# A change to a kernel

A Trainium2 kernel in raw Bass. Each change is traced through the code before it is run; then its result is given, and at the end why.

## The inputs

The reference program's inputs, by name, type and shape:

~~~text
x: float32 [10000, 128]
adj: float32 [10000, 10000]
L0_gnn_item_feat: float32 [10000, 128]
L0_gnn_W_item: float32 [128, 128]
L0_gnn_b_item: float32 [128]
L0_gnn_W_user: float32 [128, 128]
L0_gnn_b_user: float32 [128]
L1_gnn_W: float32 [128, 128]
L1_gnn_a: float32 [256, 1]
~~~

## The kernel

This version passes the check below. Parts that the changes do not touch are left out, as marked.

~~~python
from contextlib import ExitStack
import concourse.bass as bass
from concourse import mybir
ALU = mybir.AluOpType
ACT = mybir.ActivationFunctionType
F32 = mybir.dt.float32
U8 = mybir.dt.uint8
U32 = mybir.dt.uint32
AX_X = mybir.AxisListType.X
P = 128
D = 128
Q = 32
A = P // Q
IB = 512
TPB = IB // P
SB = 2 * IB
SPC = 8
LN_EPS = 1e-5
SLOPE = 0.2
F_CAP = 75.0
LEAST = 1e-37
LOWEST = -3.0e38
def resnorm_two_graph_layers(nc, x, adj, item, w_item, b_item, w_user, b_user, w_att, a_att, out):
    N = x.shape[0]
    NB = N // IB
    TAIL = N - NB * IB
    TG = -(-TAIL // Q)
    TW = TG * Q
    STEPS = -(-N // P)
    WIN = STEPS * Q
    BASE = [0, WIN, 2 * WIN, N - WIN]
    DUP = 3 * WIN - BASE[3]
    NC = -(-STEPS // SPC)
    LS = STEPS - (NC - 1) * SPC
    NP = NB * IB + IB
    HC = NC // 2
    RAW = 5
    HG = IB // Q // 2
    PW = 2 * SPC * Q
    UPB = NC
    HALVES = 2 * NC
    NK = (NB + 1) // 2
    KW = IB + TAIL
    TZ = D + 2
    OD = D + 1
    SG = 4
    SGROUPS = -(-STEPS // SG)
    S1 = 64
    WB = IB // 4
    assert NC % 2 == 0 and NB % 2 == 1 and UPB % RAW == 0 and 0 < DUP < P and TG > HG and NK == NC
    assert TAIL == 2 * P + 16 and S1 % SG == 0 and BASE[3] + S1 * Q <= NB * IB
    def steps_of(c):
        return SPC if c < NC - 1 else LS
    with ExitStack() as ctx:
        def sb(name, shape, dt=F32):
            return ctx.enter_context(nc.sbuf_tensor(name, shape, dt))
        def sem(name):
            return ctx.enter_context(nc.semaphore(name))
        mask_dram = nc.dram_tensor("mask_scratch", [NB + 1, P, NC * WB], U32, kind="Internal").ap()
        x1_dram = nc.dram_tensor("x1_scratch", [NP, D], F32, kind="Internal").ap()
        t_dram = nc.dram_tensor("t_scratch", [1, NP], F32, kind="Internal").ap()
        s_dram = nc.dram_tensor("s_scratch", [1, NP], F32, kind="Internal").ap()
# ... lines 63 to 80 left out
        area_p = sb("area_p", [P, 2 * NC * SB // 4])
        packed_in = area_p[:, :].bitcast(U32).rearrange("p (b c w) -> p b c w", b=2, c=NC)
        item_in = area_p[:, 0:3 * SPC * D].rearrange("p (b s d) -> p b s d", b=3, d=D)
        item_t = area_p[:, 3 * SPC * D:5 * SPC * D].rearrange("p (b w) -> p b w", b=2)
        area_s = sb("area_s", [P, 4, IB])
        x_in = area_s[:, 0, :].rearrange("p (t d) -> p t d", d=D)
        x_t, yz = area_s[:, 1, :], area_s[:, 2, :]
        x1_rows = area_s[:, 3, :].rearrange("p (t d) -> p t d", d=D)
        o_out = area_s[:, 0:2, :].rearrange("p b (t d) -> p (b t) d", d=D)
        bit_of = sb("bit_of", [P, SPC], U32)
        bit_inv = sb("bit_inv", [P, STEPS])
        table_warm = sb("table_warm", [P, 3])
        z_right = sb("z_right", [P, TZ])
        ident = z_right[:, 0:P]
        ones = sb("ones", [P, P])
        drop_last = sb("drop_last", [P, P])
        w_in = sb("w_in", [P, 3, D])
        w_t = sb("w_t", [P, 3, D])
        a_cols = sb("a_cols", [P, 2])
        w_ts = sb("w_ts", [P, 2])
        w_fin = sb("w_fin", [P, OD])
        b_item_row = sb("b_item_row", [P, D])
        b_user_col = sb("b_user_col", [P, 1])
        eps_col = sb("eps_col", [P, 1])
        x1_acc = sb("x1_acc", [P, IB])
        x_mean = sb("x_mean", [P, P])
        wh_mean = sb("wh_mean", [P, D])
        ts_col = sb("ts_col", [P, 2, TPB])
        ts_row = sb("ts_row", [2 * TPB, P])
        t_max = sb("t_max", [P, NB + 2])
        t_part = sb("t_part", [P, 1])
        t_top = sb("t_top", [1, 1])
        shift = sb("shift", [P, 4])
        t_blocks = sb("t_blocks", [P, 3 * Q])
        t_cols = sb("t_cols", [P, 3 * Q])
        a_col = sb("a_col", [P, STEPS])
        ab_col = sb("ab_col", [P, STEPS])
        c_col = sb("c_col", [P, STEPS])
        den = sb("den", [P, 4, 2 * TPB])
        stats = sb("stats", [P, 2 * TPB, 6])
        mv = sb("mv", [P, 2 * TPB, 2])
        std_o = sb("std_o", [P, 2 * TPB])
        rstd_o = sb("rstd_o", [P, 2 * TPB])
        mean_r = sb("mean_r", [P, 2 * TPB])
        banks = [ctx.enter_context(nc.psum_tensor(f"bank{i}", [P, IB], F32)) for i in range(8)]
        acc1 = banks[0:2]
        ps_x, ps_z, ps_tst = banks[2], banks[3:5], banks[5]
        item_banks = (banks[4:6], (banks[1], banks[3]))
        h_banks = banks[6:8]
        ps_weights = banks[2]
        ps_setup = banks[6:8]
        acc2 = (banks[0:2], banks[2:4])
        ps_out = banks[4:7]
        ps_top = banks[7]
        ps_last = banks[4:8]
        w_item_loaded = sem("w_item_loaded")
        w_item_turned = sem("w_item_turned")
        w_item_turned_sb = sem("w_item_turned_sb")
        weights_loaded = sem("weights_loaded")
        constants_made = sem("constants_made")
        weights_turned = sem("weights_turned")
        weights_turned_sb = sem("weights_turned_sb")
        wa_product = sem("wa_product")
        wa_sb = sem("wa_sb")
        setup_products = sem("setup_products")
        z_right_made = sem("z_right_made")
        item_loaded = [sem(f"item_loaded{i}") for i in range(3)]
        item_turned = sem("item_turned")
        item_turned_sb = sem("item_turned_sb")
        h_product = sem("h_product")
        h_ready = sem("h_ready")
        h_cleared = sem("h_cleared")
        adj_loaded = [sem(f"adj_loaded{i}") for i in range(RAW)]
        first_loaded = [[sem(f"first_loaded{i}{u}") for u in range(2)] for i in range(2)]
        half_turned = sem("half_turned")
        chunk_contracted = sem("chunk_contracted")
        mask_made = sem("mask_made")
        packed_to_4 = sem("packed_to_4")
        packed_to_2 = sem("packed_to_2")
        packed_to_1 = sem("packed_to_1")
        masks_stored = [sem("masks_stored0"), sem("masks_stored1")]
        x_loaded = sem("x_loaded")
        x_turned = sem("x_turned")
        x_turned_sb = sem("x_turned_sb")
        relu_done = sem("relu_done")
        residual_added = sem("residual_added")
        z_rows_ready = sem("z_rows_ready")
        norm1_stats = sem("norm1_stats")
        norm1_moments = sem("norm1_moments")
        norm1_deviations = sem("norm1_deviations")
        norm1_reciprocals = sem("norm1_reciprocals")
        scores_made = sem("scores_made")
        scores_turned = sem("scores_turned")
        scores_sb = sem("scores_sb")
        t_max_taken = sem("t_max_taken")
        x1_rows_ready = sem("x1_rows_ready")
        x1_summed = sem("x1_summed")
        x1_stored_dram = sem("x1_stored_dram")
        t_stored_dram = sem("t_stored_dram")
        s_stored_dram = sem("s_stored_dram")
        top_partial = sem("top_partial")
        top_turned = sem("top_turned")
        top_found = sem("top_found")
        top_broadcast = sem("top_broadcast")
        shifts_made = sem("shifts_made")
        t_loaded = [sem("t_loaded0"), sem("t_loaded1")]
        t_cols_made = sem("t_cols_made")
        columns_made = sem("columns_made")
        ab_made = sem("ab_made")
        awh_loaded = [sem("awh_loaded0"), sem("awh_loaded1"), sem("awh_loaded2")]
        right_ready = sem("right_ready")
        s_loaded = [sem("s_loaded0"), sem("s_loaded1")]
        s_capped = sem("s_capped")
        f_ready = sem("f_ready")
        x1_sum_product = sem("x1_sum_product")
        x1_mean_made = sem("x1_mean_made")
        wh_mean_product = sem("wh_mean_product")
        wh_mean_ready = sem("wh_mean_ready")
        mask_loaded = [sem("mask_loaded0"), sem("mask_loaded1")]
        mask_unpacked = sem("mask_unpacked")
        weights_made = sem("weights_made")
        step_contracted = sem("step_contracted")
        sums_sb = sem("sums_sb")
        out_product = sem("out_product")
        den_sb = sem("den_sb")
        den_steps = sem("den_steps")
        quotients = sem("quotients")
        exp_done = sem("exp_done")
        elu_done = sem("elu_done")
        x1_loaded = sem("x1_loaded")
        residual2_added = sem("residual2_added")
        norm2_stats = sem("norm2_stats")
        norm2_moments = sem("norm2_moments")
        norm2_deviations = sem("norm2_deviations")
        norm2_steps = sem("norm2_steps")
        rows_ready = sem("rows_ready")
        rows_stored = sem("rows_stored")
        pair_product = sem("pair_product")
        pair_den = sem("pair_den")
# ... lines 220 to 227 left out
        def blocks(eng, body):
            body(0, 0, IB, True)
            body(1, 1, IB, False)
            body(2, 0, IB, False)
            with eng.Fori(3, NB - 1, 2) as k:
                body(k, 1, IB, False)
                body(k + 1, 0, IB, False)
            body(NB, 1, TW, False)
        def super_blocks(eng, body):
            body(0, 0, SB, True)
            body(1, 1, SB, False)
            with eng.Fori(1, NK // 2 - 1) as half:
                body(2 * half, 0, SB, False)
                body(2 * half + 1, 1, SB, False)
            body(NK - 2, 0, SB, False)
            body(NK - 1, 1, KW, False)
        def is_first(k):
            return isinstance(k, int) and k == 0
        def tiles_of(width):
            return [(t, min(P, width - t * P)) for t in range(-(-width // P))]
        def last_pairs():
            tiles = tiles_of(KW)
            return [(g, tiles[2 * g:2 * g + 2]) for g in range(-(-len(tiles) // 2))]
        def load_adjacency(eng, k, u, width, quarters):
            pair, half, slot = u // 2, u % 2, u % RAW
            cols = PW if pair < HC - 1 else (SPC + LS) * Q
            if u >= RAW:
                v = u - RAW
# ... lines 256 to 259 left out
            for a in quarters:
                lo = BASE[a] + pair * PW
                if half == 0 or width == IB:
                    src = adj[bass.ds(k * IB + half * HG * Q, HG * Q), lo:lo + cols].rearrange("(g i) w -> i g w", i=Q)
                    dst = raw[a * Q:(a + 1) * Q, slot, :, 0:cols]
                else:
                    rows = TAIL - HG * Q
                    src = adj[N - rows:N, lo:lo + cols]
                    dst = raw[a * Q:a * Q + rows, slot, 0, 0:cols]
                eng.dma_start(dst, src).then_inc(adj_loaded[slot], 16)
        def load_first(eng, part, quarters):
            for u in range(2):
                for a in quarters:
                    lo = BASE[a] + part * SPC * Q
                    src = adj[u * HG * Q:(u + 1) * HG * Q, lo:lo + SPC * Q].rearrange("(g i) w -> i g w", i=Q)
                    eng.dma_start(raw[a * Q:(a + 1) * Q, u, :, part * SPC * Q:(part + 1) * SPC * Q], src).then_inc(first_loaded[part][u], 16)
        def load_item(eng, c, quarters):
            if c >= 3:
                eng.wait_ge(item_turned, c - 2)
            for a in quarters:
                rows = item[BASE[a] + c * SPC * Q:BASE[a] + (c * SPC + steps_of(c)) * Q, :]
                eng.dma_start(item_in[a * Q:(a + 1) * Q, c % 3, 0:steps_of(c), :],
                              rows.rearrange("(s j) d -> j s d", j=Q)).then_inc(item_loaded[c % 3], 16)
        @block.sync
        def _(sp):
# ... lines 285 to 287 left out
            def load_x(k, width):
                if not is_first(k):
                    sp.wait_ge(x_turned, k)
                if width == IB:
                    rows = x[bass.ds(k * IB, IB), :].rearrange("(t p) d -> p t d", p=P)
                    for t in (0, TPB // 2):
                        sp.dma_start(x_in[:, t:t + TPB // 2, :], rows[:, t:t + TPB // 2, :]).then_inc(x_loaded, 16)
                else:
                    full = TAIL // P
                    sp.dma_start(x_in[:, 0:full, :], x[NB * IB:NB * IB + full * P, :].rearrange("(t p) d -> p t d", p=P)).then_inc(x_loaded, 16)
                    sp.dma_start(x_in[0:TAIL - full * P, full, :], x[NB * IB + full * P:N, :]).then_inc(x_loaded, 16)
# ... lines 299 to 319 left out
            def block_loads(k, par, width, first):
                if first:
                    return
                load_x(k, width)
                for u in range(UPB):
                    load_adjacency(sp, k, u, width, (0, 1))
            blocks(sp, block_loads)
            def load_mask(k, par):
                for half in range(2):
                    src = mask_dram[bass.ds(2 * k + half, 1), :, :].rearrange("o p (c w) -> (o p) c w", w=WB)
                    sp.dma_start(packed_in[:, par, :, half * WB:(half + 1) * WB], src).then_inc(mask_loaded[par], 16)
            def load_x1(k):
                if not is_first(k):
                    sp.wait_ge(residual2_added, k)
                sp.dma_start(x1_in.rearrange("p (t d) -> p t d", d=D),
                             x1_dram[bass.ds(k * SB, SB), :].rearrange("(t p) d -> p t d", p=P)).then_inc(x1_loaded, 16)
            def load_t(part):
                lo, hi = (0, S1) if part == 0 else (S1, STEPS)
                for a in range(A):
                    src = t_dram[:, BASE[a] + lo * Q:BASE[a] + hi * Q].rearrange("o (s j) -> (o s) j", j=Q)
                    if part == 0:
                        src = src.rearrange("(b s) j -> s b j", s=Q)
                        dst = t_blocks[a * Q:(a + 1) * Q, 0:S1].rearrange("p (b j) -> p b j", j=Q)
                    else:
                        dst = t_blocks[a * Q:a * Q + hi - lo, S1:S1 + Q]
                    sp.dma_start(dst, src).then_inc(t_loaded[part], 16)
            def load_right(part):
                lo, hi = ((0, S1 // 2), (S1 // 2, S1), (S1, STEPS))[part]
                for a in range(A):
                    rows = x1_dram[BASE[a] + lo * Q:BASE[a] + hi * Q, :]
                    sp.dma_start(awh[a * Q:(a + 1) * Q, lo:hi, :], rows.rearrange("(s j) d -> j s d", j=Q)).then_inc(awh_loaded[part], 16)
            last = NB * HALVES
            sp.wait_ge(h_ready, NC)
            for half in range(2):
                sp.wait_ge(masks_stored[half], 16 * 4)
            load_mask(0, 0)
            load_mask(1, 1)
            sp.wait_ge(x1_stored_dram, 16 * NB)
            sp.wait_ge(half_turned, last + 2 * 6)
            load_right(0)
            sp.wait_ge(t_stored_dram, 16 * NB)
            sp.wait_ge(s_stored_dram, 16 * NB)
            load_t(0)
            sp.wait_ge(half_turned, last + 2 * 8)
            sp.dma_start(f_row[:, 0:SB], s_dram[:, 0:SB].to_broadcast([P, SB])).then_inc(s_loaded[0], 16)
            load_right(1)
            sp.wait_ge(chunk_contracted, NC * (NB + 1))
            load_x1(0)
            sp.wait_ge(t_stored_dram, 16 * (NB + 1))
            load_t(1)
            sp.wait_ge(x1_stored_dram, 16 * (NB + 1))
            load_right(2)
            sp.wait_ge(half_turned, last + HALVES)
            sp.wait_ge(s_stored_dram, 16 * (NB + 1))
            sp.dma_start(f_row[:, SB:NP], s_dram[:, SB:NP].to_broadcast([P, NP - SB])).then_inc(s_loaded[1], 16)
            for half in range(2):
                sp.wait_ge(masks_stored[half], 16 * (NB + 1))
            def layer2(k, par, width, first):
                if not (isinstance(k, int) and k >= NK - 1):
                    if not (isinstance(k, int) and k >= NK - 2):
                        sp.wait_ge(mask_unpacked, (k + 1) * NC)
                        load_mask(k + 2, par)
                    load_x1(k + 1)
            super_blocks(sp, layer2)
            sp.wait_ge(pair_rows_dve, 1)
            lo = (NK - 1) * SB
            sp.dma_start(out[lo:lo + 4 * P, :].rearrange("(t p) d -> p t d", p=P), o_out[:, 0:4, :]).then_inc(rows_stored, 16)
        @block.gpsimd
        def _(pool):
            nc.gpsimd.memset(ones[:, :], 1.0).then_inc(constants_made, 1)
            nc.gpsimd.memset(ident, 0.0).then_inc(constants_made, 1)
            pool.wait_ge(constants_made, 2)
            nc.gpsimd.affine_select(out=ident, in_=ident, compare_op=ALU.not_equal, fill=1.0, base=0,
                                    pattern=[[-1, P]], channel_multiplier=1).then_inc(constants_made, 1)
            for n in range(SPC):
                bit = 1 << (SPC - 1 - n)
                nc.gpsimd.memset(bit_of.bitcast(U8)[:, 4 * n:4 * n + 4], bit)
                last = nc.gpsimd.memset(bit_inv[:, n:STEPS:SPC], 1.0 / bit)
            last.then_inc(constants_made, 1)
            nc.gpsimd.memset(eps_col[:, :], LN_EPS)
            nc.gpsimd.memset(x1_acc[:, :], 0.0)
            nc.gpsimd.memset(t_blocks[:, :], 0.0)
            nc.gpsimd.memset(t_max[:, :], LOWEST).then_inc(constants_made, 1)
            pool.wait_ge(constants_made, 4)
            nc.gpsimd.affine_select(out=drop_last[:, :], in_=ident, compare_op=ALU.not_equal, fill=-1.0, base=1 - P,
                                    pattern=[[0, P]], channel_multiplier=1).then_inc(constants_made, 1)
            pool.wait_ge(constants_made, 6)
            nc.gpsimd.affine_select(out=drop_last[:, :], in_=drop_last[:, :], compare_op=ALU.not_equal, fill=0.0, base=2 - 2 * P,
                                    pattern=[[1, P]], channel_multiplier=1).then_inc(constants_made, 1)
            whole = DUP // Q
            pool.wait_ge(constants_made, 7)
            nc.gpsimd.memset(bit_inv[3 * Q:P, 0:whole], 0.0).then_inc(constants_made, 1)
            pool.wait_ge(constants_made, 8)
            nc.gpsimd.memset(bit_inv[3 * Q:3 * Q + DUP % Q, whole:whole + 1], 0.0).then_inc(constants_made, 1)
            pool.wait_ge(constants_made, 9)
            pool.wait_ge(h_ready, 1)
            nc.gpsimd.memset(h[3 * Q:P, 0:whole, :], 0.0).then_inc(h_cleared, 1)
            pool.wait_ge(h_cleared, 1)
            nc.gpsimd.memset(h[3 * Q:3 * Q + DUP % Q, whole:whole + 1, :], 0.0).then_inc(h_cleared, 1)
        @block.tensor
        def _(pe):
            def item_transposes(c):
                pe.wait_ge(item_loaded[c % 3], 16 * A * (c // 3 + 1))
                if c >= 2:
                    pe.wait_ge(item_turned_sb, c - 1)
                for s in range(steps_of(c)):
                    mm = nc.tensor.transpose(item_banks[c % 2][s // 4][:, (s % 4) * P:(s % 4 + 1) * P], item_in[:, c % 3, s, :], ident)
                mm.then_inc(item_turned, 1)
            def h_products(c):
                pe.wait_ge(item_turned_sb, c + 1)
                if c >= 1:
                    pe.wait_ge(h_ready, c)
                for s in range(steps_of(c)):
                    mm = nc.tensor.matmul(h_banks[s // 4][:, (s % 4) * D:(s % 4 + 1) * D],
                                          item_t[:, c % 2, s * P:(s + 1) * P], w_t[:, 0, :], start=True, stop=True)
                mm.then_inc(h_product, 1)
            pe.wait_ge(constants_made, 3)
            pe.wait_ge(w_item_loaded, 16 * 2)
            nc.tensor.transpose(ps_weights[:, 0:D], w_in[:, 0, :], ident).then_inc(w_item_turned, 1)
            item_transposes(0)
            item_transposes(1)
            pe.wait_ge(w_item_turned_sb, 1)
            h_products(0)
            item_transposes(2)
            h_products(1)
            def z_rows(k, width):
                pe.wait_ge(residual_added, k + 1)
                if is_first(k):
                    pe.wait_ge(z_right_made, 1)
                else:
                    pe.wait_ge(x1_rows_ready, k)
                for t, m in tiles_of(width):
                    mm = nc.tensor.matmul(ps_z[t // 2][0:m, (t % 2) * TZ:(t % 2 + 1) * TZ], yz[:, t * P:t * P + m], z_right[:, :],
                                          start=True, stop=True)
                mm.then_inc(z_rows_ready, 1)
            def scores_back(k):
                pe.wait_ge(scores_made, k + 1)
                if not is_first(k):
                    pe.wait_ge(scores_sb, k)
                nc.tensor.transpose(ps_tst[0:2 * TPB, 0:P], ts_col[:, :, :].rearrange("p o t -> p (o t)"), ident).then_inc(scores_turned, 1)
            def contract(k, par, width, first):
                live = width if width == IB else TAIL
                def x_transposes():
                    pe.wait_ge(x_loaded, 32 * (k + 1))
                    if not first:
                        pe.wait_ge(x_turned_sb, k)
                    for t, m in (tiles_of(width) if width == IB else tiles_of(TAIL)):
                        mm = nc.tensor.transpose(ps_x[:, t * P:t * P + m], x_in[0:m, t, :], z_right[0:m, 0:m])
                    mm.then_inc(x_turned, 1)
                if not first:
                    x_transposes()
                for c in range(NC):
                    if first:
                        pe.wait_ge(h_ready, c + 1)
                    if first and c == 0:
                        pe.wait_ge(h_cleared, 2)
                    if first and c == 2:
                        pe.wait_ge(weights_loaded, 16 * 5)
                        for n in (1, 2):
                            mm = nc.tensor.transpose(ps_weights[:, n * D:(n + 1) * D], w_in[:, n, :], ident)
                        mm.then_inc(weights_turned, 1)
                    if first and c == 3:
                        pe.wait_ge(weights_turned_sb, 1)
                        nc.tensor.matmul(ps_weights[:, 3 * D:3 * D + 2], w_t[:, 2, :], a_cols[:, :], start=True, stop=True).then_inc(wa_product, 1)
                    if first and c == 4:
                        pe.wait_ge(wa_sb, 1)
                        x_transposes()
                    pe.wait_ge(half_turned, k * HALVES + 2 * c + 2)
                    if c == 0 and not (isinstance(k, int) and k < 2):
                        pe.wait_ge(relu_done, k - 1)
                    if c == (6 if first else 4):
                        pe.wait_ge(x_turned_sb, k + 1)
                        nc.tensor.matmul(acc1[par][:, 0:live], w_t[:, 1, :], x_t[:, 0:live], start=False, stop=False)
                    for s in range(steps_of(c)):
                        mm = nc.tensor.matmul(acc1[par][:, 0:live], h[:, c * SPC + s, :],
                                              adj_t[:, c % 2, s * width:s * width + live],
                                              start=(c == 0 and s == 0), stop=(c == NC - 1 and s == LS - 1))
                    mm.then_inc(chunk_contracted, 1)
                    if first:
                        if c + 3 < NC:
                            item_transposes(c + 3)
                        if c + 2 < NC:
                            h_products(c + 2)
                        if c == NC - 1:
                            pe.wait_ge(constants_made, 7)
                            nc.tensor.matmul(ps_setup[0][:, 0:2], ones[:, :], w_ts[:, :], start=True, stop=True)
                            nc.tensor.matmul(ps_setup[1][:, 0:D], drop_last[:, :], w_in[:, 2, :], start=True, stop=True).then_inc(setup_products, 1)
                    if not first:
                        if c == 2:
                            z_rows(k - 1, IB)
                        if c == 7:
                            scores_back(k - 1)
            blocks(pe, contract)
            z_rows(NB, TAIL)
            pe.wait_ge(top_partial, 1)
            nc.tensor.transpose(ps_top[0:1, 0:P], t_part[:, :], ident).then_inc(top_turned, 1)
            pe.wait_ge(top_found, 1)
            nc.tensor.matmul(ps_top[:, P:P + 1], ones[0:1, :], t_top[0:1, 0:1], start=True, stop=True).then_inc(top_broadcast, 1)
            scores_back(NB)
            def out_products(k, width):
                pe.wait_ge(sums_sb, 2 * (k + 1))
                if not is_first(k):
                    pe.wait_ge(quotients, k)
                for t, m in tiles_of(width):
                    mm = nc.tensor.matmul(ps_out[t // 3][0:m, (t % 3) * OD:(t % 3 + 1) * OD], sums[:, t * P:t * P + m], w_fin[:, :],
                                          start=True, stop=True)
                mm.then_inc(out_product, 1)
            def layer2(k, par, width, first):
                if not (isinstance(k, int) and k < 2):
                    pe.wait_ge(sums_sb, 2 * (k - 1))
                for b in range(STEPS):
                    if first and b % SG == 0:
                        pe.wait_ge(right_ready, b // SG + 1)
                    pe.wait_ge(weights_made, k * STEPS + b + 1)
                    slot = b % SPC
                    nc.tensor.matmul(acc2[par][0][:, 0:IB], awh[:, b, :], prob[:, slot, 0:IB], start=b == 0, stop=b == STEPS - 1)
                    nc.tensor.matmul(acc2[par][1][:, 0:width - IB], awh[:, b, :], prob[:, slot, IB:width],
                                     start=b == 0, stop=b == STEPS - 1).then_inc(step_contracted, 1)
                    if b == 6 and not first:
                        out_products(k - 1, SB)
                    if first and b == 40:
                        pe.wait_ge(x1_summed, NB + 1)
                        for t in range(TPB):
                            mm = nc.tensor.matmul(ps_top[:, 0:P], x1_acc[:, t * P:(t + 1) * P], ones[:, :],
                                                  start=t == 0, stop=t == TPB - 1)
                        mm.then_inc(x1_sum_product, 1)
                    if first and b == 48:
                        pe.wait_ge(x1_mean_made, 1)
                        nc.tensor.matmul(ps_top[:, 2 * P:2 * P + D], x_mean[:, :], w_in[:, 2, :], start=True, stop=True).then_inc(wh_mean_product, 1)
            super_blocks(pe, layer2)
            pe.wait_ge(quotients, NK - 1)
            for g, tiles in last_pairs():
                pe.wait_ge(sums_sb, 2 * NK - 1 if g < 2 else 2 * NK)
                for t, m in tiles:
                    mm = nc.tensor.matmul(ps_last[g][0:m, (t % 2) * OD:(t % 2 + 1) * OD], sums[:, t * P:t * P + m], w_fin[:, :],
                                          start=True, stop=True)
                mm.then_inc(pair_product, 1)
        @block.vector
        def _(dve):
            dve.wait_ge(w_item_turned, 1)
            nc.vector.tensor_copy(w_t[:, 0, :], ps_weights[:, 0:D]).then_inc(w_item_turned_sb, 1)
            for c in range(3):
                dve.wait_ge(item_turned, c + 1)
                if c == 2:
                    dve.wait_ge(h_product, 1)
                nc.vector.tensor_copy(item_t[:, c % 2, 0:IB], item_banks[c % 2][0][:, :])
                nc.vector.tensor_copy(item_t[:, c % 2, IB:2 * IB], item_banks[c % 2][1][:, :]).then_inc(item_turned_sb, 1)
            def half_transposed(k, c, half, width):
                u = 2 * (c // 2) + half
                steps = steps_of(c)
                groups = HG if half == 0 or width == IB else TG - HG
                if is_first(k) and c < 2:
                    dve.wait_ge(first_loaded[c][u], 16 * A)
                elif c % 2 == 0:
                    apart = 1 if u % RAW < 2 else 0
                    dve.wait_ge(adj_loaded[u % RAW], (k * (UPB // RAW) + u // RAW + 1 - apart) * (16 * A))
                if half == 0 and not (is_first(k) and c < 2):
                    dve.wait_ge(chunk_contracted, k * NC + c - 1)
                    dve.wait_ge(mask_made, k * NC + c - 1)
                dst = adj_t[:, c % 2, 0:steps * width].rearrange("p (s g i) -> p s g i", s=steps, i=Q)[:, :, half * HG:half * HG + groups, :]
                src = raw[:, u % RAW, 0:groups, (c % 2) * SPC * Q:((c % 2) * SPC + steps) * Q].rearrange("p g (s i) -> p s g i", i=Q)
                nc.vector.transpose(dst, src).then_inc(half_turned, 1)
            def residual(k, width):
                dve.wait_ge(relu_done, k + 1)
                nc.vector.tensor_tensor(yz[:, 0:width], yz[:, 0:width], x_t[:, 0:width], ALU.add).then_inc(residual_added, 1)
            def z_of(t):
                return ps_z[t // 2], (t % 2) * TZ
            def row_stats1(k, width):
                dve.wait_ge(z_rows_ready, k + 1)
                tiles = tiles_of(width)
                for t, m in tiles:
                    bank, at = z_of(t)
                    last = nc.vector.bn_stats(stats[0:m, t, :], bank[0:m, at:at + D])
                last.then_inc(norm1_stats, 1)
                dve.wait_ge(norm1_stats, k + 1)
                nc.vector.nop(nofuse=True)
                for t, m in tiles:
                    last = nc.vector.bn_aggr(mv[0:m, t, :], stats[0:m, t, :])
                last.then_inc(norm1_moments, 1)
            def scores(k, width):
                nt = len(tiles_of(width))
                dve.wait_ge(norm1_deviations, k + 1)
                nc.vector.reciprocal(rstd_o[:, 0:nt], std_o[:, 0:nt]).then_inc(norm1_reciprocals, 1)
                dve.wait_ge(norm1_reciprocals, k + 1)
                if not is_first(k):
                    dve.wait_ge(scores_turned, k)
                for q in range(-(-nt // 2)):
                    m = min(2, nt - 2 * q)
                    last = nc.vector.tensor_tensor(ts_col[:, :, 2 * q:2 * q + m].rearrange("p o t -> p t o"),
                                                   ps_z[q][:, 0:m * TZ].rearrange("p (t d) -> p t d", d=TZ)[:, :, D:TZ],
                                                   rstd_o[:, 2 * q:2 * q + m, None].to_broadcast([P, m, 2]), ALU.mult)
                last.then_inc(scores_made, 1)
                dve.wait_ge(scores_made, k + 1)
                if width == IB:
                    nc.vector.reduce_max(t_max[:, bass.ds(k, 1)], ts_col[:, 0, :], AX_X).then_inc(t_max_taken, 1)
                else:
                    nc.vector.reduce_max(t_max[:, NB:NB + 1], ts_col[:, 0, 0:2], AX_X)
                    nc.vector.tensor_copy(t_max[0:TAIL - 2 * P, NB + 1:NB + 2], ts_col[0:TAIL - 2 * P, 0, 2:3]).then_inc(t_max_taken, 1)
            def normed(k, width):
                if not is_first(k):
                    dve.wait_ge(x1_stored_dram, 16 * k)
                    dve.wait_ge(x1_summed, k)
                for t, m in tiles_of(width):
                    bank, at = z_of(t)
                    last = nc.vector.tensor_scalar(x1_rows[0:m, t, :], bank[0:m, at:at + D], mv[0:m, t, 0:1],
                                                   rstd_o[0:m, t:t + 1], ALU.subtract, ALU.mult)
                last.then_inc(x1_rows_ready, 1)
            def summed(k, width):
                dve.wait_ge(x1_rows_ready, k + 1)
                if width == IB:
                    nc.vector.tensor_tensor(x1_acc[:, :], x1_acc[:, :], x1_rows.rearrange("p t d -> p (t d)"), ALU.add).then_inc(x1_summed, 1)
                else:
                    dve.wait_ge(x1_summed, k)
                    nc.vector.tensor_tensor(x1_acc[:, 0:2 * D], x1_acc[:, 0:2 * D], x1_rows[:, 0:2, :].rearrange("p t d -> p (t d)"), ALU.add)
                    live = TAIL - 2 * P
                    nc.vector.tensor_tensor(x1_acc[0:live, 2 * D:3 * D], x1_acc[0:live, 2 * D:3 * D], x1_rows[0:live, 2, :], ALU.add).then_inc(x1_summed, 1)
            packs = packing[:, :].rearrange("p (s w) -> p s w", w=WB)
            def pack1(k, c, width):
                dve.wait_ge(mask_made, k * NC + c + 1)
                w = width // 4
                m = mask_out[:, c % 2, 0:SPC * width].bitcast(U32).rearrange("p (s w) -> p s w", s=SPC)
                nc.vector.scalar_tensor_tensor(out=packs[:, 0:4, 0:w], in0=m[:, 0:4, :], scalar=4, in1=m[:, 4:8, :],
                                               op0=ALU.logical_shift_left, op1=ALU.bitwise_or).then_inc(packed_to_4, 1)
            def pack2(k, c, width):
                dve.wait_ge(packed_to_4, k * NC + c + 1)
                w = width // 4
                nc.vector.scalar_tensor_tensor(out=packs[:, 4:6, 0:w], in0=packs[:, 0:2, 0:w], scalar=2, in1=packs[:, 2:4, 0:w],
                                               op0=ALU.logical_shift_left, op1=ALU.bitwise_or).then_inc(packed_to_2, 1)
            def pack3(k, c, width):
                dve.wait_ge(packed_to_2, k * NC + c + 1)
                if c % HC == 0 and not is_first(k):
                    dve.wait_ge(masks_stored[c // HC], 16 * k)
                w = width // 4
                at = (c % HC) * WB
                nc.vector.scalar_tensor_tensor(out=packed[:, c // HC, at:at + w], in0=packs[:, 4, 0:w], scalar=1,
                                               in1=packs[:, 5, 0:w], op0=ALU.logical_shift_left, op1=ALU.bitwise_or).then_inc(packed_to_1, 1)
            def h_added(c):
                n = steps_of(c)
                dve.wait_ge(h_product, c + 1)
                for q in range(-(-n // 4)):
                    m = min(4, n - 4 * q)
                    last = nc.vector.tensor_tensor(h[:, c * SPC + 4 * q:c * SPC + 4 * q + m, :],
                                                   h_banks[q][:, 0:m * D].rearrange("p (s d) -> p s d", d=D),
                                                   b_item_row[:, None, :].to_broadcast([P, m, D]), ALU.add)
                last.then_inc(h_ready, 1)
            def transposes(k, par, width, first):
                for c in range(NC):
                    one = (k, c - 1, width) if c >= 1 else (k - 1, NC - 1, IB)
                    two = (k, c - 2, width) if c >= 2 else (k - 1, NC + c - 2, IB)
                    if first and c < 2:
                        h_added(c)
                    half_transposed(k, c, 0, width)
                    if not first or c >= 2:
                        pack2(*two)
                    half_transposed(k, c, 1, width)
                    if not first or c >= 2:
                        pack3(*two)
                    if not first or c >= 1:
                        pack1(*one)
                    if first and c == 3:
                        dve.wait_ge(weights_turned, 1)
                        nc.vector.tensor_copy(w_t[:, 1:3, :].rearrange("p n d -> p (n d)"), ps_weights[:, D:3 * D]).then_inc(weights_turned_sb, 1)
                    if first and c == 4:
                        dve.wait_ge(wa_product, 1)
                        nc.vector.tensor_copy(w_ts[:, :], ps_weights[:, 3 * D:3 * D + 2]).then_inc(wa_sb, 1)
                    if first and c >= 2:
                        h_added(c)
                    if isinstance(k, int) and k == 1 and c == 1:
                        dve.wait_ge(setup_products, 1)
                        nc.vector.scalar_tensor_tensor(out=z_right[:, D:TZ], in0=ps_setup[0][:, 0:2], scalar=-1.0 / D, in1=w_ts[:, :],
                                                       op0=ALU.mult, op1=ALU.add)
                        nc.vector.tensor_copy(w_fin[:, 0:D], ps_setup[1][:, 0:D])
                        nc.vector.tensor_copy(w_fin[:, D:OD], ident[:, P - 1:P]).then_inc(z_right_made, 1)
                    if not first:
                        if c == 2:
                            residual(k - 1, IB)
                        if c == 4:
                            row_stats1(k - 1, IB)
                        if c == 5:
                            scores(k - 1, IB)
                            normed(k - 1, IB)
                        if c == 6:
                            summed(k - 1, IB)
            blocks(dve, transposes)
            residual(NB, TAIL)
            pack2(NB, NC - 2, TW)
            pack3(NB, NC - 2, TW)
            row_stats1(NB, TAIL)
            scores(NB, TAIL)
            dve.wait_ge(t_max_taken, NB + 1)
            nc.vector.reduce_max(t_part[:, :], t_max[:, :], AX_X).then_inc(top_partial, 1)
            pack1(NB, NC - 1, TW)
            dve.wait_ge(top_turned, 1)
            nc.vector.reduce_max(t_top[:, :], ps_top[0:1, 0:P], AX_X).then_inc(top_found, 1)
            pack2(NB, NC - 1, TW)
            dve.wait_ge(t_loaded[0], 16 * A)
            nc.vector.transpose(t_cols[:, 0:S1], t_blocks[:, 0:S1]).then_inc(t_cols_made, 1)
            dve.wait_ge(top_broadcast, 1)
            top = ps_top[:, P:P + 1]
            nc.vector.tensor_scalar(shift[:, 2:3], top, -1.0, F_CAP / (1.0 - SLOPE), ALU.mult, ALU.add)
            nc.vector.tensor_scalar(shift[:, 0:1], top, -1.0, None, ALU.mult)
            nc.vector.tensor_scalar(shift[:, 1:2], top, 1.0 - SLOPE, None, ALU.mult).then_inc(shifts_made, 1)
            def capped(k):
                dve.wait_ge(s_loaded[0 if is_first(k) else 1], 16)
                mine = f_row[:, 0:SB] if is_first(k) else f_row[:, bass.ds(k * SB, SB)]
                nc.vector.tensor_scalar(mine, mine, shift[:, 2:3], None, ALU.min).then_inc(s_capped, 1)
            def ab_columns(part):
                lo, hi = (0, S1) if part == 0 else (S1, STEPS)
                dve.wait_ge(columns_made, part + 1)
                nc.vector.tensor_tensor(ab_col[:, lo:hi], a_col[:, lo:hi], bit_inv[:, lo:hi], ALU.mult).then_inc(ab_made, 1)
            dve.wait_ge(shifts_made, 1)
            capped(0)
            dve.wait_ge(constants_made, 9)
            ab_columns(0)
            normed(NB, TAIL)
            pack3(NB, NC - 1, TW)
            summed(NB, TAIL)
            def unpack(k, par, width, c):
                w = width // 4
                n = steps_of(c)
                if c == 0:
                    dve.wait_ge(mask_loaded[par], (k + 1) * 16 if par == 1 else (k + 2) * 16)
                if is_first(k) and c == 0:
                    dve.wait_ge(chunk_contracted, NC * (NB + 1))
                if not (is_first(k) and c < 2):
                    dve.wait_ge(weights_made, k * STEPS + ((c - 1) * SPC if c > 0 else -LS))
                nc.vector.tensor_tensor(unpacked[:, c % 2, 0:n, 0:w], packed_in[:, par, c, None, 0:w].to_broadcast([P, n, w]),
                                        bit_of[:, 0:n, None].to_broadcast([P, n, w]), ALU.bitwise_and).then_inc(mask_unpacked, 1)
            def quotient(k, width):
# ... lines 749 to 756 left out
                if is_first(k):
                    dve.wait_ge(wh_mean_ready, 1)
                else:
                    dve.wait_ge(rows_ready, k)
                for t, m in tiles_of(width):
# ... lines 762 to 784 left out
            def scales2(k, width):
                nt = len(tiles_of(width))
                dve.wait_ge(norm2_deviations, k + 1)
                nc.vector.reciprocal(rstd_o[:, 0:nt], std_o[:, 0:nt]).then_inc(norm2_steps, 1)
                dve.wait_ge(norm2_steps, 2 * k + 1)
                nc.vector.scalar_tensor_tensor(out=mean_r[:, 0:nt], in0=mv[:, 0:nt, 0:1].rearrange("p t o -> p (t o)"), scalar=-1.0,
                                               in1=rstd_o[:, 0:nt], op0=ALU.mult, op1=ALU.mult).then_inc(norm2_steps, 1)
            def layer2(k, par, width, first):
# ... lines 793 to 796 left out
                for c in range(NC):
# ... lines 798 to 800 left out
                    for n in range(steps_of(c)):
# ... lines 802 to 804 left out
                        elif not first:
                            dve.wait_ge(step_contracted, k * STEPS + (n - LS + 1 if n < LS else n - LS - SPC + 1))
                        lhs = f_row[:, k * SB:k * SB + width] if isinstance(k, int) else f_row[:, bass.ds(k * SB, width)]
                        nc.vector.scalar_tensor_tensor(out=prob[:, n, 0:width], in0=lhs, scalar=c_col[:, b:b + 1],
                                                       in1=unpacked[:, c % 2, n, 0:width // 4].bitcast(U8),
                                                       op0=ALU.max, op1=ALU.mult).then_inc(weights_made, 1)
                        if n == 2:
                            if c < NC - 1:
                                unpack(k, par, width, c + 1)
                            elif not (isinstance(k, int) and k == NK - 1):
                                unpack(k + 1, 1 - par, KW if isinstance(k, int) and k == NK - 2 else SB, 0)
                    if first and c == 2:
                        dve.wait_ge(t_loaded[1], 16 * A)
# ... lines 818 to 878 left out
        def _(act):
            def item_copied(c):
                act.wait_ge(item_turned, c + 1)
                if c >= 2:
                    act.wait_ge(h_product, c - 1)
                n = steps_of(c) * P
                for q in range(-(-n // IB)):
                    hi = min(n, (q + 1) * IB)
                    last = nc.scalar.copy(item_t[:, c % 2, q * IB:hi], item_banks[c % 2][q][:, 0:hi - q * IB])
                last.then_inc(item_turned_sb, 1)
            load_item(act, 0, (2, 3))
            load_item(act, 1, (2, 3))
# ... lines 891 to 896 left out
            def mask_chunk(k, c, width):
                act.wait_ge(half_turned, k * HALVES + 2 * c + 2)
                if not (is_first(k) and c < 2):
                    act.wait_ge(packed_to_4, k * NC + c - 1)
                w = steps_of(c) * width
                nc.scalar.activation(mask_out[:, c % 2, 0:w], adj_t[:, c % 2, 0:w], ACT.Sign).then_inc(mask_made, 1)
            def store_masks(k, half):
                act.wait_ge(packed_to_1, k * NC + (half + 1) * HC)
                act.dma_start(mask_dram[bass.ds(k, 1), :, half * HC * WB:(half + 1) * HC * WB].rearrange("o p w -> (o p) w"),
                              packed[:, half, :]).then_inc(masks_stored[half], 16)
            def loads_ahead(k, c, nxt):
                for u in (c + RAW - 1, c + RAW):
                    if u < UPB:
                        load_adjacency(act, k, u, IB if nxt else TW, (2, 3))
                    elif nxt:
                        load_adjacency(act, k + 1, u - UPB, nxt, (2, 3))
            def relu(k, par, width):
                act.wait_ge(chunk_contracted, NC * (k + 1))
                if not is_first(k):
                    act.wait_ge(z_rows_ready, k)
                nc.scalar.activation(yz[:, 0:width], acc1[par][:, 0:width], ACT.Relu, bias=b_user_col[:, 0:1]).then_inc(relu_done, 1)
            def x_copied(k, live):
                act.wait_ge(x_turned, k + 1)
                if not is_first(k):
                    act.wait_ge(residual_added, k)
                nc.scalar.copy(x_t[:, 0:live], ps_x[:, 0:live]).then_inc(x_turned_sb, 1)
            def deviations(k, width):
                nt = len(tiles_of(width))
                act.wait_ge(norm1_moments, k + 1)
                if not is_first(k):
                    act.wait_ge(norm1_reciprocals, k)
                nc.scalar.activation(std_o[:, 0:nt], mv[:, 0:nt, 1:2].rearrange("p t o -> p (t o)"), ACT.Sqrt,
                                     bias=eps_col[:, 0:1]).then_inc(norm1_deviations, 1)
            def x1_stored(k):
                act.wait_ge(x1_rows_ready, k + 1)
                act.dma_start(x1_dram[bass.ds(k * IB, IB), :].rearrange("(t p) d -> p t d", p=P), x1_rows).then_inc(x1_stored_dram, 16)
            def scores_out(k):
                act.wait_ge(scores_turned, k + 1)
                if not is_first(k):
                    act.wait_ge(t_stored_dram, 16 * k)
                    act.wait_ge(s_stored_dram, 16 * k)
                nc.scalar.copy(ts_row[:, :], ps_tst[0:2 * TPB, 0:P]).then_inc(scores_sb, 1)
                act.wait_ge(scores_sb, k + 1)
                act.dma_start(t_dram[:, bass.ds(k * IB, IB)].rearrange("o (t p) -> (o t) p", p=P), ts_row[0:TPB, :]).then_inc(t_stored_dram, 16)
                act.dma_start(s_dram[:, bass.ds(k * IB, IB)].rearrange("o (t p) -> (o t) p", p=P), ts_row[TPB:2 * TPB, :]).then_inc(s_stored_dram, 16)
            def layer1(k, par, width, first, nxt=IB):
                live = width if width == IB else TAIL
                for c in range(NC):
                    if c % 2 == 1:
# ... lines 946 to 981 left out
            def columns(part):
                lo, hi = (0, S1) if part == 0 else (S1, STEPS)
                act.wait_ge(t_cols_made, part + 1)
                t = t_cols[:, lo:hi]
                nc.scalar.activation(a_col[:, lo:hi], t, ACT.Exp, bias=shift[:, 0:1])
                nc.scalar.activation(c_col[:, lo:hi], t, ACT.Exp, bias=shift[:, 1:2], scale=-(1.0 - SLOPE)).then_inc(columns_made, 1)
            def f_part(k):
                act.wait_ge(s_capped, k + 1)
                mine = f_row[:, 0:SB] if is_first(k) else f_row[:, bass.ds(k * SB, SB)]
                nc.scalar.activation(mine, mine, ACT.Exp, bias=shift[:, 1:2], scale=1.0 - SLOPE).then_inc(f_ready, 1)
            def right_factors(lo, hi):
                for g in range(lo // SG, -(-hi // SG)):
                    n = min(hi, (g + 1) * SG)
                    for b in range(g * SG, n):
                        nc.scalar.activation(awh[:, b, 0:D - 1], awh[:, b, 0:D - 1], ACT.Copy, scale=ab_col[:, b:b + 1])
                    nc.scalar.copy(awh[:, g * SG:n, D - 1:D], ab_col[:, g * SG:n, None]).then_inc(right_ready, 1)
# ... lines 998 to 1091 left out
_INS = ['x', 'adj', 'L0_gnn_item_feat', 'L0_gnn_W_item', 'L0_gnn_b_item', 'L0_gnn_W_user', 'L0_gnn_b_user', 'L1_gnn_W', 'L1_gnn_a']
def kernel(**inputs):
# ... lines 1094 to 1099 left out
    for name in _INS:
        a = _np.ascontiguousarray(inputs[name])
        arrays[f"in_{name}_dram"] = a
        args.append(nc.dram_tensor(f"in_{name}_dram", a.shape, _mybir.dt.from_np(a.dtype), kind="ExternalInput").ap())
    out = nc.dram_tensor("out_0_dram", inputs['x'].shape, _mybir.dt.float32, kind="ExternalOutput").ap()
# ... lines 1105 to 1108 left out
~~~

## The check

Each version is built for the chip and then run in the instruction-level simulator with its race detector on. The run must end, and the outputs must be finite and agree with the reference within bounds. A version can fail by a data race, a semaphore race, a deadlock, NaN or inf, wrong values, a read of memory that it has not written, or a refusal by the build. The simulator fills memory that was never written with NaN and refuses most reads of bytes that still belong to an earlier tile. The race detector takes semaphore waits and drains, with what follows from them, as order. Queue order serves between TensorE's matmuls and transposes, except in the row-tile case below; on another engine it does not order a compute instruction's write after an earlier compute instruction's read, whatever the distance. It also counts as data races, when nothing orders them, two engines on one PSUM bank and 32-partition quadrant, reads included; two matmuls from different row tiles of one tiling mode into one bank and quadrant; and two Pool instructions in which different Q7 cores both read or both write the same 16 partitions, the cores being counted from each operand's start partition. A wait on an engine's compute instruction covers its earlier compute instructions. Most reads of SBUF or PSUM bytes last written under another tensor's name are refused, padding included.

## Change 1, to the kernel above

~~~diff
--- before.py
+++ after.py
@@ -147,6 +147,7 @@
         item_loaded = [sem(f"item_loaded{i}") for i in range(3)]
         item_turned = sem("item_turned")
         item_turned_sb = sem("item_turned_sb")
+        item_turned_dve = sem("item_turned_dve")
         h_product = sem("h_product")
         h_ready = sem("h_ready")
         h_cleared = sem("h_cleared")
@@ -418,15 +419,20 @@
             nc.gpsimd.memset(h[3 * Q:3 * Q + DUP % Q, whole:whole + 1, :], 0.0).then_inc(h_cleared, 1)
         @block.tensor
         def _(pe):
+            def item_copied_by(c):
+                if c < 3:
+                    pe.wait_ge(item_turned_dve, c + 1)
+                else:
+                    pe.wait_ge(item_turned_sb, c - 2)
             def item_transposes(c):
                 pe.wait_ge(item_loaded[c % 3], 16 * A * (c // 3 + 1))
                 if c >= 2:
-                    pe.wait_ge(item_turned_sb, c - 1)
+                    item_copied_by(c - 2)
                 for s in range(steps_of(c)):
                     mm = nc.tensor.transpose(item_banks[c % 2][s // 4][:, (s % 4) * P:(s % 4 + 1) * P], item_in[:, c % 3, s, :], ident)
                 mm.then_inc(item_turned, 1)
             def h_products(c):
-                pe.wait_ge(item_turned_sb, c + 1)
+                item_copied_by(c)
                 if c >= 1:
                     pe.wait_ge(h_ready, c)
                 for s in range(steps_of(c)):
@@ -558,12 +564,14 @@
         def _(dve):
             dve.wait_ge(w_item_turned, 1)
             nc.vector.tensor_copy(w_t[:, 0, :], ps_weights[:, 0:D]).then_inc(w_item_turned_sb, 1)
-            for c in range(3):
+            def first_items(c):
                 dve.wait_ge(item_turned, c + 1)
                 if c == 2:
                     dve.wait_ge(h_product, 1)
                 nc.vector.tensor_copy(item_t[:, c % 2, 0:IB], item_banks[c % 2][0][:, :])
-                nc.vector.tensor_copy(item_t[:, c % 2, IB:2 * IB], item_banks[c % 2][1][:, :]).then_inc(item_turned_sb, 1)
+                nc.vector.tensor_copy(item_t[:, c % 2, IB:2 * IB], item_banks[c % 2][1][:, :]).then_inc(item_turned_dve, 1)
+            first_items(0)
+            first_items(1)
             def half_transposed(k, c, half, width):
                 u = 2 * (c // 2) + half
                 steps = steps_of(c)
@@ -676,6 +684,8 @@
                         pack3(*two)
                     if not first or c >= 1:
                         pack1(*one)
+                    if first and c == 1:
+                        first_items(2)
                     if first and c == 3:
                         dve.wait_ge(weights_turned, 1)
                         nc.vector.tensor_copy(w_t[:, 1:3, :].rearrange("p n d -> p (n d)"), ps_weights[:, D:3 * D]).then_inc(weights_turned_sb, 1)
~~~

### Trace

1. The diff, hunk by hunk.
 - Hunk 1 adds the semaphore `item_turned_dve`.
 - Hunk 2 adds the PE helper `item_copied_by(c)`: `item_turned_dve >= c + 1` for c < 3, else `item_turned_sb >= c - 2`. `item_transposes` calls it with c - 2 and `h_products` with c, replacing waits on `item_turned_sb` of c - 1 and c + 1. Banks 1, 3, 4, 5 and `item_t` are involved.
 - Hunk 3 turns the DVE loop over c = 0..2 into `first_items(c)`, which increments `item_turned_dve`; only c = 0 and 1 run up front.
 - Hunk 4 calls `first_items(2)` in `transposes` when `first and c == 1`, after `pack1(0, 0)`.

2. Do the new counts match their producers? DVE increments `item_turned_dve` once per call, giving 1, 2, 3 for chunks 0, 1, 2. ACT's `item_copied(c)` still ends with `then_inc(item_turned_sb, 1)`. The old wait for chunk 3 was 4, after three DVE increments, so ACT starts at chunk 3. Its first increment now gives 1, and c - 2 = 1. UPB = NC is even and a multiple of RAW = 5, so for NC = 10:
 - Chunk 6 waits for 4, chunk 9 for 7; ACT posts seven increments for chunks 3 to 9.
 - `item_transposes(4)` needs chunk 2, so DVE 3; `item_transposes(5)` needs chunk 3, so sb 1; `item_transposes(9)` needs chunk 7, so sb 5.
 
 The numbers agree.

3. Can different increments meet one wait? If one semaphore had been kept, the later DVE copy of chunk 2 and ACT's copy of chunk 3 could have posted in either order. With two semaphores each has one producing engine in queue order and is never cleared in the printed lines. The split closes the question. One more semaphore stays below the 256 on the core that the Trainium skill's overview gives, of which some are reserved, as the printed list is under 150.

4. Can the deferred copy deadlock with PE? PE order by hand:
 - `item_transposes(0)` and `(1)` need loads only.
 - `h_products(0)` needs DVE 1.
 - `item_transposes(2)` needs DVE 1.
 - `h_products(1)` needs DVE 2 and `h_ready` 1.
 
 DVE posts 1 and 2 from the up-front calls, then enters c = 0, where `h_added(0)` waits `h_product >= 1` and posts `h_ready` 1. PE proceeds.
 Contract c = 0 waits `h_ready` 1, `h_cleared` 2 and `half_turned` 2. Pool's clearing needs only `h_ready` 1 and constants. DVE's two c = 0 halves need only `first_loaded[0]`. Chunk 0 contracts.
 PE then runs `item_transposes(3)` on DVE 2, and `h_products(2)` waits for DVE 3 and `h_ready` 2.

5. Does DVE reach `first_items(2)` from there? In c = 1, `h_added(1)` needs `h_product` 2, already posted by `h_products(1)` before the contraction. Both halves need `first_loaded[1]` and skip the other waits because `c < 2`. `pack2` and `pack3` are skipped. `pack1(0, 0)` waits `mask_made >= 1`, from ACT's `mask_chunk(0, 0)`, which waits `half_turned >= 2` only. Then `first_items(2)` waits `item_turned` 3 (posted before contract) and `h_product` 1. It posts DVE 3. No circle in the printed waits.

6. Could ACT block before `mask_chunk(0, 0)`? The body of `layer1` is partly left out. An `item_copied(3)` ahead of it would need `item_turned` 4 and `h_product` 2, both reached without any mask. An `item_copied(4)` ahead of it would close a circle, since `item_transposes(4)` now needs DVE 3, which follows `mask_made` 1. ACT item loads for chunks 3, 4, 5 need `item_turned` 1, 2, 3, all posted before contract. The printed lines show no circle, and the hidden placement remains a small uncertainty.

7. What follows at c = 2? DVE's `half_transposed(0, 2, 0)` needs `chunk_contracted` 1 and `mask_made` 1, both earlier. `pack2`, `pack3` and `pack1` for chunks 0 and 1 need masks, and ACT can make mask 1 from `half_turned` 4. `h_added(2)` waits `h_product` 3; PE can issue `h_products(2)` after DVE 3 and `h_ready` 2, which both lie in DVE's c = 1. Contract c = 1 then needs `half_turned` 4, already made. The pipeline advances.

8. Is `item_t` raced? Chunk 2 writes half 0.
 - Its old reader is `h_products(0)`, closed by `h_product >= 1`; that chain also orders the write after DVE's chunk 0 write.
 - Its new reader, `h_products(2)`, waits DVE 3, posted by the second copy and covering the first.
 - ACT's chunk 4 write waits `h_product >= 3`, after that reader.
 - ACT's chunk 3 can now overlap the DVE copy in time, but writes half 1, after `h_product` 2. That product waited for DVE 2, so it is also ordered after DVE's chunk 1 write.

9. Is a PSUM bank shared in the wider window? The PSUM page of the Trainium skill makes two engines in one bank and quadrant a collision, reads included.
 - DVE chunk 2 reads banks 4 and 5. PE's neighbours then write banks 1 and 3 (`item_transposes(3)`), bank 0 (`acc1[0]`) and, after the h waits, 6 and 7.
 - The next write of banks 4 and 5 is `item_transposes(4)`, which waits DVE 3.
 - ACT's chunk 3 reads banks 1 and 3, after PE's write, which waited DVE 2 for DVE's old reads.
 - ACT's chunk 4 read of 4 and 5 follows that guarded PE write.
 - Weight transposes use bank 2.
 - `h_added(0)` now runs while `item_transposes(2)` may run: banks 6 and 7 against 4 and 5.
 
 All are disjoint or ordered.

10. Did anyone rely on chunk 2 being copied before `half_turned` or `h_ready` 1? `load_item` guards its slots by `item_turned`, a PE count. Pool's memsets touch `h`. SP's `load_mask`, which reuses `area_p`, waits `h_ready >= NC`, hence after all h products and all copies they waited for. Bank 1 for `acc1[1]` is reused at k = 1, after `h_products(9)` waited for the last ACT copy. `first_items(2)` is traced only in `body(0, 0, IB, True)`, outside the hardware loop, with the same legal PSUM-to-SBUF copies as before.

11. Weighing. No fault appears in counts, order, banks or values. The riskiest new access is DVE's late read of banks 4 and 5 with its write to `item_t` half 0. `item_copied_by(2)` before `item_transposes(4)` and before `h_products(2)`, plus `dve.wait_ge(h_product, 1)`, close it. The remaining doubt is the unprinted ACT order and any hidden use of `item_turned_sb`. The forecast is a pass.

Verdict before the run: it passes the check (chance of passing: 91 in 100).

### Result

The version passed the check. It also gave the right result on a Trainium2 chip.

## Why change 1 passed

A near version failed with a semaphore race:

~~~text
SemaphoreRace: Activation (I-6399) increments semaphore 115:item_turned_sb from 3 to 4 and is not ordered after PE (I-762)'s wait for it >= 3, which can be met by DVE (I-3491) (incremented it to 3) and also by this update: on hardware the wait may pass after either.
~~~

From that version to this one:

~~~diff
--- before.py
+++ after.py
@@ -148,4 +148,5 @@
         item_turned = sem("item_turned")
         item_turned_sb = sem("item_turned_sb")
+        item_turned_dve = sem("item_turned_dve")
         h_product = sem("h_product")
         h_ready = sem("h_ready")
@@ -419,13 +420,18 @@
         @block.tensor
         def _(pe):
+            def item_copied_by(c):
+                if c < 3:
+                    pe.wait_ge(item_turned_dve, c + 1)
+                else:
+                    pe.wait_ge(item_turned_sb, c - 2)
             def item_transposes(c):
                 pe.wait_ge(item_loaded[c % 3], 16 * A * (c // 3 + 1))
                 if c >= 2:
-                    pe.wait_ge(item_turned_sb, c - 1)
+                    item_copied_by(c - 2)
                 for s in range(steps_of(c)):
                     mm = nc.tensor.transpose(item_banks[c % 2][s // 4][:, (s % 4) * P:(s % 4 + 1) * P], item_in[:, c % 3, s, :], ident)
                 mm.then_inc(item_turned, 1)
             def h_products(c):
-                pe.wait_ge(item_turned_sb, c + 1)
+                item_copied_by(c)
                 if c >= 1:
                     pe.wait_ge(h_ready, c)
@@ -564,5 +570,5 @@
                     dve.wait_ge(h_product, 1)
                 nc.vector.tensor_copy(item_t[:, c % 2, 0:IB], item_banks[c % 2][0][:, :])
-                nc.vector.tensor_copy(item_t[:, c % 2, IB:2 * IB], item_banks[c % 2][1][:, :]).then_inc(item_turned_sb, 1)
+                nc.vector.tensor_copy(item_t[:, c % 2, IB:2 * IB], item_banks[c % 2][1][:, :]).then_inc(item_turned_dve, 1)
             first_items(0)
             first_items(1)
~~~

The easiest place to break was PE's first look at chunk 2. DVE now copies that chunk late, in `first_items(2)` after `pack1(0, 0)`, while ACT's `item_copied(3)` needs only `item_turned` 4 and `h_product` 2. PE can supply both before DVE's third copy, so the two copies are unordered.

In the near version both posted to `item_turned_sb`. `h_products(2)` waited for `c + 1` = 3 and `item_transposes(4)` for `c - 1` = 3. The count could reach 3 by DVE's chunk 2 or by ACT's chunk 3, which is what the message reports. I-762 is likely one of those two waits. Passing early could let PE read `item_t` half 0 before chunk 2 is there, or write banks 4 and 5 under DVE's read.

Here DVE alone posts `item_turned_dve`, and `item_copied_by(2)` waits for 3 of it. Chunks from 3 on wait for `c - 2` of ACT's own count.

The kernel before the change was protected by order: all three DVE copies preceded `h_added(0)`. `h_products(1)` waits for `h_ready` 1, so ACT's wait for `h_product` 2 came after the third DVE increment. The deciding rule is that an increment which a wait did not count must be ordered after that wait or after the increments that it counted; the message reports one that is ordered after neither.

The trace in hindsight. The forecast was right. Step 3 decided it: one semaphore would take DVE's chunk 2 and ACT's chunk 3 in either order, and the split removes that. Step 2 supports it with the counts: DVE 1 to 3, and `c - 2` giving 1 for chunk 3, 4 for chunk 6 and 7 for chunk 9. Steps 8 and 9 then close `item_t` and banks 1, 3, 4 and 5.

Step 6 rested on left-out lines of `layer1`: where ACT places `item_copied(4)` relative to `mask_chunk(0, 0)`. The pass settles that no deadlock arises there, and the chip run also gave the right result.

To carry over. When a copy by one engine is moved later and another engine posts to the same semaphore, check whether the handshake that ordered their increments still does. If it does not, and the increment that a wait does not count is not ordered after that wait either, give each engine its own count and recompute every wait from the chunk it protects.
